# A change to a kernel

A Trainium2 kernel in raw Bass. Each change is traced through the code before it is run; then its result is given, and at the end why.

## The inputs

The reference program's inputs, by name, type and shape:

~~~text
x: float32 [2, 256, 256]
ctx_1024: float32 [2, 4096, 256]
mask_1x1xSxS2_if1: int32 [1, 1, 256, 4096]
mask_SxS2_ff0: float32 [256, 4096]
L0_xattn_Wq: float32 [256, 256]
L0_xattn_bq: float32 [256]
L0_xattn_Wk: float32 [256, 256]
L0_xattn_bk: float32 [256]
L0_xattn_Wv: float32 [256, 256]
L0_xattn_bv: float32 [256]
L0_xattn_Wo: float32 [256, 256]
L0_xattn_bo: float32 [256]
L0_attn_norm_w: float32 [256]
L0_attn_in_w: float32 [1024, 256]
L0_attn_in_b: float32 [1024]
L0_attn_dwa_k: float32 [512, 1, 4]
L0_attn_dwa_b: float32 [512]
L0_attn_A: float32 [512, 16]
L0_attn_Bm: float32 [16, 512]
L0_attn_sym_k: float32 [512, 1, 9]
L0_attn_sym_b: float32 [512]
L0_attn_pw_w: float32 [512, 512]
L0_attn_pw_b: float32 [512]
L0_attn_ha_w: float32 [256, 512]
L0_attn_ha_b: float32 [256]
L0_attn_hb_w: float32 [256, 512]
L0_attn_hb_b: float32 [256]
L0_attn_fuse_w: float32 [512, 512]
L0_attn_fuse_b: float32 [512]
L0_attn_out_w: float32 [256, 512]
L0_attn_out_b: float32 [256]
L0_ffn_ln1_g: float32 [256]
L0_ffn_ln1_b: float32 [256]
L0_ffn_w1: float32 [1024, 256]
L0_ffn_b1: float32 [1024]
L0_ffn_ln2_g: float32 [1024]
L0_ffn_ln2_b: float32 [1024]
L0_ffn_w2: float32 [256, 1024]
L0_ffn_b2: float32 [256]
L1_xattn_Wq: float32 [256, 256]
L1_xattn_bq: float32 [256]
L1_xattn_Wk: float32 [256, 256]
L1_xattn_bk: float32 [256]
L1_xattn_Wv: float32 [256, 256]
L1_xattn_bv: float32 [256]
L1_attn_Wq: float32 [256, 1024]
L1_attn_Wk: float32 [256, 1024]
L1_attn_Wv: float32 [256, 1024]
L1_attn_Wo: float32 [1024, 256]
L1_ffn_expert_embeddings: float32 [8, 256]
L1_ffn_first_linear: float32 [8, 512, 256]
L1_ffn_second_linear: float32 [8, 256, 512]
~~~

## The kernel

This version passes the check below. Parts that the changes do not touch are left out, as marked.

~~~python
import itertools
from contextlib import ExitStack
import numpy as np
import concourse.bass as bass
from concourse import mybir
F32 = mybir.dt.float32
BF16 = mybir.dt.bfloat16
I32 = mybir.dt.int32
ALU = mybir.AluOpType
ACT = mybir.ActivationFunctionType
AX = mybir.AxisListType
P = 128
B, S, S2, D = 2, 256, 4096, 256
T = B * S
TT = T // P
CT = D // P
H, DH = 16, 16
G = 4
GPB = H // G
NG = B * GPB
KC = S2 // P
CH = 512
NCH = S2 // CH
ROWS = 6 * DH
KROWS = ROWS + 3
VW = DH + 1
MASKED = -(2.0 ** 100)
K_PARTS = (0, 0, 0, 1, 1, 2)
Q_PARTS = (0, 1, 2, 0, 1, 0)
# ... lines 30 to 32 left out
TAPS_A, LEFT_A = 4, 1
TAPS_B, LEFT_B = 9, 4
PAD = S + 8
# ... lines 36 to 41 left out
COLS = {"bq": 2, "bk": 2, "in_b": 8, "dwa_b": 4, "sym_b": 4, "pw_b": 4, "ha_b": 2, "hb_b": 2,
        "fuse_b": 4, "norm_w": 2, "dwa_k": 16, "sym_k": 36, "bq1": 2, "bk1": 2}
ROW_NAMES = {"bo": 256, "out_b": 256, "g1": 256, "b1": 256, "w1b": 1024, "g2": 1024, "b2": 1024,
             "w2b": 256, "bv": 256, "bv1": 256}
GROUPS = B * (H // 4)
QUARTERS = 4
# ... lines 48 to 61 stand in the diff
    for name, n in sizes.items():
        out[name] = at
        at += n
    return out, at
COL_AT, N_COLS = offsets(COLS)
# ... lines 67 to 69 left out
def units_by(step):
    return min(UNITS + step + 1 + min(AHEAD, (step + 1) // RAMP), GROUPS * UNITS)
def ring_slots():
    turn = itertools.count()
    keys, values, exps, tops, contexts = {}, {}, {}, {}, {}
    for c in range(ROUNDS):
        for i in range(2):
            if c < NCH:
                keys[0, c, i] = next(turn)
            if c in VALUES_AT:
                values[0, VALUES_AT[c], i] = next(turn)
# ... lines 81 to 108 left out
def build(nc, t):
    ctx = ExitStack()
    with ctx:
        arena = ctx.enter_context(nc.sbuf_tensor("arena", [P, 56960], F32))
        psum = ctx.enter_context(nc.psum_tensor("psum", [P, 8, 512], F32))
        def sem(name):
            return ctx.enter_context(nc.semaphore(name))
        def f32(at, n):
            return arena[:, at:at + n]
        def b16(at, n):
            return arena[:, at:at + n // 2].bitcast(BF16)
        KST = [b16(8192 * i, 16384).rearrange("p (j n) -> p j n", j=G) for i in range(2)]
        CTX = [f32(16384 + 1024 * i, 1024).rearrange("p (c n) -> p c n", c=CT) for i in range(SLOTS)]
# ... lines 122 to 126 left out
        QST = b16(37392, 8192).rearrange("p (h n) -> p h n", h=H)
        PR = [f32(41488 + 1024 * i, 1024) for i in range(4)]
        KPT = [b16(at, 1536).rearrange("p (r n) -> p r n", r=3) for at in (45584, 46352, 47120, 41488, 42256, 43024)]
# ... lines 130 to 133 left out
        at = 50448
        IDENT = f32(at, 128); at += 128
        IDENTB = b16(at, 128); at += 64
        COLT = f32(at, N_COLS); at += N_COLS
# ... lines 138 to 146 left out
        SD = f32(at, 8); at += 8
        FLAGF = f32(at, 4); at += 4
        TABLES = f32(at, 2); at += 2
        FLAG = arena[0:1, at:at + 1].bitcast(I32); at += 1
        ONES = f32(at, 128); at += 128
        AW = f32(at, IT * DS).rearrange("p (t s) -> p t s", t=IT); at += IT * DS
# ... lines 153 to 160 stand in the diff
            return COLT[:, COL_AT[name] + i:COL_AT[name] + i + 1]
        def ring_bank(slot):
            return psum[:, 4 + slot % RING, :]
# ... lines 164 to 187 left out
        VAL = f32(29696, IT * B * PAD).rearrange("p (m b n) -> p m b n", m=IT, b=B)
# ... lines 189 to 200 left out
        UH = [f32(at, 1024).rearrange("p (t f) -> p t f", t=1) for at in (24576, 25600, 53120, 54144)]
# ... lines 202 to 235 left out
        PM = [f32(at, 512).rearrange("p (t n) -> p t n", t=2) for at in (40960, 41472, 46096, 46608)]
        PTM = [f32(at, 512) for at in (41984, 42496, 45072, 45584)]
        HEAD_SCORES = [psum[:, bank, :] for bank in (0, 1, 6, 7)]
# ... lines 239 to 243 left out
        def keys(n, qt):
            return P if causal_head(n) and qt == 0 else S
# ... lines 246 to 263 left out
        at = 52096
# ... lines 265 to 281 left out
        NEGM = f32(at, 4); at += 4
        assert at <= 53120
        kparts = nc.dram_tensor("kparts", [B, 3, D, S2], BF16, kind="Internal").ap()
# ... lines 285 to 296 stand in the diff
        ln_sd = sem("ln_sd")
# ... lines 298 to 304 stand in the diff
        k_copied = sem("k_copied")
        k_split = sem("k_split")
        k_low = sem("k_low")
        k_stored = [sem(f"k_stored{i}") for i in range(PLACES)]
        k_stacked = [[sem(f"k_stacked{i}_{q}") for q in range(QUARTERS)] for i in range(2)]
        ring_filled = sem("ring_filled")
        ring_drained = sem("ring_drained")
        s_ready = sem("s_ready")
        s_maxed = sem("s_maxed")
        m_step = sem("m_step")
        pv_done = sem("pv_done")
        pv_copied = sem("pv_copied")
        norm_step = sem("norm_step")
        out_stored = sem("out_stored")
# ... lines 319 to 334 left out
        """.split()
        on = {name: sem(name) for name in SIGNALS}
        def by_part_of(ap):
# ... lines 338 to 351 stand in the diff
            return t["ctxT"][b].rearrange("(c p) n -> p c n", p=P)[:, :, c * CH:(c + 1) * CH]
# ... lines 353 to 364 stand in the diff
                sp.dma_start(kparts[b, :, f * P:(f + 1) * P, c * CH:(c + 1) * CH].rearrange("r p n -> p r n"),
                             KPT[place(r)]).then_inc(k_stored[place(r)], 16)
            def load_stack(gg, quarter):
                b, g = gg // GPB, gg % GPB
                at = slice(quarter * 2 * CH, (quarter + 1) * 2 * CH)
                for r in range(6):
                    src = kparts[b, K_PARTS[r], g * G * DH:(g + 1) * G * DH, at]
                    sp.dma_start(KST[gg % 2][r:ROWS:6, :, at],
                                 src.rearrange("(j d) n -> d j n", d=DH)).then_inc(k_stacked[gg % 2][quarter], 16)
            def load_ctx(b, c, again):
                n = load_number(b, c, again)
                sp.dma_start(CTX[n % SLOTS], ctx_chunk(b, c)).then_inc(ctx_loaded[n % SLOTS], 16)
            def first_values_done(c):
                sp.wait_ge(ring_drained, VALUE_AT[0, c, 1] + 1)
            def chunks_stored(first):
# ... lines 380 to 402 stand in the diff
                    sp.wait_ge(mask_step, 8)
                    sp.dma_start(arena[ROWS:KROWS, 8192:16384], t["ones"]).then_inc(late_loaded, 16)
                    sp.dma_start(BV, t["rows"][:, ROW_AT["bv"]:ROW_AT["bv"] + 256].broadcast_to((P, 256)))\
                      .then_inc(late_loaded, 16)
# ... lines 407 to 415 stand in the diff
                    chunks_stored(4)
                    load_stack(0, 2)
            chunks_stored(6)
# ... lines 419 to 422 left out
            for c in range(SLOTS):
                first_values_done(c + 2)
                load_ctx(1, c, 0)
            for gg in range(GROUPS - 2):
                for quarter in range(QUARTERS):
                    if gg < 2:
                        c = 4 * gg + quarter
                        for f in range(CT):
                            store_k(1, c, f)
                        sp.wait_ge(ring_drained, KEY_AT[1, c, 1] + 1)
                        if c < 2:
                            load_ctx(1, c + SLOTS, 0)
                        else:
                            load_ctx(1, c - 2, 1)
                    if gg == 3 and quarter < 2:
                        sp.wait_ge(ring_drained, VALUE_AT[1, quarter, 1] + 1)
                        load_ctx(1, quarter + SLOTS, 1)
                    if gg == 2 and quarter == 0:
                        for r in range(3):
                            stored(piece_number(1, 7, 1) - r)
                    sp.wait_ge(pv_done, KC * gg + 8 * (quarter + 1))
                    load_stack(gg + 2, quarter)
            def load(dst, src, name):
                sp.dma_start(dst, src).then_inc(on[name], 16)
# ... lines 447 to 473 left out
            def load_mask(n):
                unit, half = n // 2, n % 2
                if n >= 2:
                    sp.wait_ge(on["e_masked"], 4 * (n - 1))
                qt = unit % 2
                load(MRING[half], t["mask1"][qt * P:(qt + 1) * P, half * 2048:(half + 1) * 2048],
                     f"mask1_loaded{half}")
            for n in range(5):
                load_mask(n)
            sp.wait_ge(on["e_scores"], 16)
            load(CTXK[1], t["ctx"][1].rearrange("(k p) c -> p k c", p=P), "ctxk_loaded1")
            load_mask(5)
            sp.wait_ge(on["x_ready"], 3 * TT)
            for n in range(4):
                at = slice(n * 1024, (n + 1) * 1024)
                load(CTXT[1][:, :, at], by_part_of(t["ctxT"][1])[:, :, at], f"ctxt_loaded{n + 1}")
            for n in range(6, 8):
                load_mask(n)
# ... lines 492 to 507 left out
        def _(pool):
            nc.gpsimd.memset(IDENT, 0.0).then_inc(built, 1)
# ... lines 510 to 513 left out
            for m in (IDENT, IDENTB):
                nc.gpsimd.affine_select(out=m, in_=m, compare_op=ALU.not_equal, fill=1.0, base=0,
                                        pattern=[[-1, P]], channel_multiplier=1).then_inc(built, 1)
            nc.gpsimd.memset(V[:, :, :, DH:VW], 1.0).then_inc(built, 1)
            nc.gpsimd.memset(V_flat[:, KC * H * VW:KC * H * VW + 16], 0.0).then_inc(built, 1)
            def low_part(r):
# ... lines 520 to 531 stand in the diff
            pool.wait_ge(on["c_a_weights"], 2)
            nc.gpsimd.memset(AWK, 0.0).then_inc(on["c_a_weights"], 1)
            nc.gpsimd.memset(ABIAS, 0.0).then_inc(on["c_a_weights"], 1)
            pool.wait_ge(on["c_a_weights"], 4)
# ... lines 536 to 540 left out
            for b in range(B):
# ... lines 542 to 544 left out
            for piece in range(16):
# ... lines 546 to 549 left out
                nc.gpsimd.tensor_tensor(out, out, T2[piece % 2], ALU.add).then_inc(on["f_roped"], 1)
            for n in range(32):
                pool.wait_ge(on["f_inverse"], n + 1)
                part = PM[n % 4][:, 0, 0:keys(n, 0)]
                nc.gpsimd.tensor_scalar(part, part, FRI[:, 2 * n:2 * n + 1], None, ALU.mult)\
# ... lines 555 to 559 left out
        def _(act):
            def load_ctx(c):
                act.dma_start(CTX[c], ctx_chunk(0, c)).then_inc(ctx_loaded[c], 16)
            def load_mask(i):
                qt, half = i // 2, i % 2
                at = slice(half * 2048, (half + 1) * 2048)
                act.dma_start(MASKI[:, qt, at], t["mask"][qt * P:(qt + 1) * P, at]).then_inc(mask_loaded[qt], 16)
# ... lines 567 to 587 stand in the diff
                nc.scalar.activation(KPT[place(r)][:, 0, :], ring_bank(slot), ACT.Identity, bias=bias).then_inc(k_copied, 1)
                nc.scalar.activation(K32[r % 3], ring_bank(slot), ACT.Identity, bias=bias).then_inc(ring_drained, 1)
            def copy_values(b, c, i):
                slot, kc = VALUE_AT[b, c, i], 4 * c + 2 * i
                act.wait_ge(ring_filled, slot + 1)
                nc.scalar.activation(V[:, kc:kc + 2, :, 0:DH],
                                     ring_bank(slot).rearrange("p (o h d) -> p o h d", o=2, h=H),
                                     ACT.Copy).then_inc(ring_drained, 1)
            def copy_tops(gg):
                for pair in range(2):
                    slot, b, j = TOP_AT[gg, pair], gg // GPB, G * (gg % GPB) + 2 * pair
                    act.wait_ge(ring_filled, slot + 1)
                    nc.scalar.activation(QST[ROWS:KROWS, j:j + 2, b * S:(b + 1) * S],
                                         ring_heads(slot)[ROWS:KROWS], ACT.Copy).then_inc(ring_drained, 1)
# ... lines 602 to 614 left out
            def copy_context(gg):
                slot = CONTEXT_AT[gg]
                act.wait_ge(ring_filled, slot + 1)
                if gg:
# ... lines 619 to 625 stand in the diff
                    if c in VALUES_AT:
                        copy_values(0, VALUES_AT[c], i)
            nc.scalar.activation(TABLES[:, 1:2], ONES[:, 0:1], ACT.Exp)
            copy_tops(0)
            for gg in range(GROUPS):
                for m in range(KC // 2):
# ... lines 632 to 635 left out
                    if keys_at(gg, m):
                        copy_keys(1, *keys_at(gg, m))
# ... lines 638 to 646 left out
            def root(first=0, last=TT):
                sqrts[0] += 1
                act.wait_ge(ln_var, sqrts[0])
                nc.scalar.activation(SD[:, first:last], SD[:, 4 + first:4 + last], ACT.Sqrt).then_inc(ln_sd, 1)
            turns = [1]
            def copy_turned(dst, scale=None):
                for c in range(CT):
                    act.wait_ge(ht_psum, CT * turns[0] + c + 1)
                    if scale is None:
                        nc.scalar.activation(dst[:, c, :], psum[:, 6 + c, :], ACT.Copy).then_inc(ht_ready, 1)
                    else:
                        nc.scalar.activation(dst[:, c, :], psum[:, 6 + c, :], ACT.Identity,
                                             scale=col(scale, c)).then_inc(ht_ready, 1)
# ... lines 660 to 728 left out
            def gelus(b):
                for n in range(4 * b, 4 * b + 4):
                    act.wait_ge(on["d_hidden"], n + 1)
                    part = UH[n // 2][:, 0, n % 2 * 512:(n % 2 + 1) * 512]
# ... lines 733 to 742 left out
            def copy_turned_half(b):
                act.wait_ge(ht_psum, CT * (turns[0] + 1))
                nc.scalar.activation(HTE[:, :, batch(b)], psum[:, 7, :].rearrange("p (c n) -> p c n", c=CT), ACT.Copy)\
                  .then_inc(ht_ready, CT)
# ... lines 747 to 815 left out
            def head_exps(n):
# ... lines 817 to 819 left out
                src = PM[n % 4] if causal_head(n) else HEAD_SCORES[n % 4].rearrange("p (t n) -> p t n", t=2)
                for qt in range(2):
                    seen = keys(n, qt)
                    signal(nc.scalar.activation(PM[n % 4][:, qt, 0:seen], src[:, qt, 0:seen], ACT.Exp, scale=-1.0,
# ... lines 824 to 856 left out
        def _(dve):
# ... lines 858 to 865 left out
            nc.vector.tensor_scalar(SD[:, 4:8], mean[:, :, 1], 1e-5, None, ALU.add).then_inc(ln_var, 1)
            dve.wait_ge(ln_sd, 1)
            nc.vector.reciprocal(SD[:, 4:8], SD[:, 0:4]).then_inc(ln_step, 1)
            dve.wait_ge(ln_step, 2 * TT + 1)
# ... lines 870 to 891 stand in the diff
                rest, parts = K32[r % 3], KPT[place(r)]
                idx = 2 * NCH * b + 2 * c + f
                dve.wait_ge(k_copied, idx + 1)
                dve.wait_ge(ring_drained, KEY_AT[b, c, f] + 1)
                nc.vector.tensor_tensor(rest, rest, parts[:, 0, :], ALU.subtract).then_inc(k_split, 1)
                dve.wait_ge(k_split, 2 * idx + 1)
                nc.vector.tensor_copy(parts[:, 1, :], rest).then_inc(k_split, 1)
            def mask_part(i):
                qt, half = i // 4, i % 4
                if half == 0:
                    dve.wait_ge(mask_loaded[qt], 32)
                at = slice(half * 2 * CH, (half + 1) * 2 * CH)
                nc.vector.tensor_scalar(MASKB[:, qt, at], MASKI[:, qt, at], 0.0, MASKED, ALU.is_equal, ALU.mult)\
                  .then_inc(mask_step, 1)
            def row_tops(n):
                g, i = divmod(n, UNITS)
# ... lines 908 to 911 left out
            def split_max(g):
                n = 5 * g
                dve.wait_ge(s_maxed, UNITS * (g + 1))
# ... lines 915 to 927 left out
            def normalise(gg):
                b, g = gg // GPB, gg % GPB
# ... lines 930 to 934 left out
                nc.vector.reciprocal(RINV, turned[:, :, :, DH]).then_inc(norm_step, 1)
                dve.wait_ge(norm_step, n + 1)
                out = CTXN[:, 2 * b:2 * b + 2, G * DH * g:G * DH * (g + 1)].rearrange("p t (j d) -> p t j d", j=G)
                nc.vector.tensor_tensor(out, turned[:, :, :, 0:DH],
                                        RINV.unsqueeze(3).broadcast_to((P, 2, G, DH)), ALU.mult)\
                  .then_inc(norm_step, 1)
                dve.wait_ge(norm_step, n + 2)
                flat = CTXN[:, 2 * b:2 * b + 2, G * DH * g:G * DH * (g + 1)]
                bv = BV[:, G * DH * g:G * DH * (g + 1)].unsqueeze(1).broadcast_to((P, 2, G * DH))
                nc.vector.tensor_tensor(flat, flat, bv, ALU.add).then_inc(norm_step, 1)
# ... lines 945 to 950 left out
            def quantise_weights():
                dve.wait_ge(on["raw_loaded"], 32)
                for n, w in enumerate((W1RAW, W2RAW)):
                    nc.vector.tensor_reduce(WSUM[:, n:n + 1], w, AX.X, ALU.add, apply_absolute_value=True)\
# ... lines 955 to 961 left out
                for n, (w, tw) in enumerate(((W1RAW, TW1), (W2RAW, TW2))):
                    flat = tw.rearrange("p a b -> p (a b)")
                    signal = on["w_quantised"]
                    nc.vector.tensor_scalar(w, w, WSC[:, n:n + 1], ROUND, ALU.mult, ALU.add).then_inc(signal, 1)
                    dve.wait_ge(signal, 3 * n + 1)
                    nc.vector.tensor_scalar(w, w, ROUND, 1.0, ALU.subtract, ALU.min).then_inc(signal, 1)
                    dve.wait_ge(signal, 3 * n + 2)
# ... lines 969 to 988 stand in the diff
                    for _ in range(UNITS_AT.get(c, (0, 0))[i]):
                        row_tops(n)
                        if n == UNITS - 1:
                            split_max(0)
                        n += 1
            for step in range(GROUPS * KC):
                for n in range(units_by(step - 1), units_by(step)):
                    row_tops(n)
                    if n % UNITS == UNITS - 1:
                        split_max(n // UNITS)
# ... lines 999 to 1001 left out
                if k % 2 == 1 and step >= 3:
                    before = divmod(step // 2 - 1, KC // 2)
                    if keys_at(*before):
                        split_keys(1, *keys_at(*before))
# ... lines 1006 to 1009 left out
            def take_root(first=0, last=TT):
                roots[0] += 1
                dve.wait_ge(ln_sd, roots[0])
                mark(nc.vector.reciprocal(SD[:, 4 + first:4 + last], SD[:, first:last]))
                done()
            def ask_root(first, last, factor=1.0, eps=1e-5):
                out, var = SD[:, 4 + first:4 + last], mean[:, first:last, 1]
                if factor == 1.0:
                    ins = nc.vector.tensor_scalar(out, var, eps, None, ALU.add)
                else:
                    ins = nc.vector.tensor_scalar(out, var, factor, eps, ALU.mult, ALU.add)
                ins.then_inc(ln_var, 1)
# ... lines 1022 to 1029 left out
            def add_to_x(name, n, add, first=0, last=TT):
                for i in range(first, last + 1):
                    if i < last:
                        dve.wait_ge(on[name], i + 1)
                        x_ready(add(i))
# ... lines 1035 to 1045 left out
            for i in range(TT):
                centred(HS, X, i).then_inc(h_ready, 1)
            dve.wait_ge(h_ready, 2 * TT)
# ... lines 1049 to 1059 left out
            def gate(b, m):
                dve.wait_ge(on["c_fuse"], IT * b + m + 1)
                nc.vector.scalar_tensor_tensor(out=YG[:, m, batch(b)], in0=psum[:, FUSE_BANKS[b][m], 0:S],
                                               scalar=col("fuse_b", m), in1=GATE[:, m, batch(b)],
                                               op0=ALU.add, op1=ALU.mult).then_inc(on["c_gated"], 1)
# ... lines 1065 to 1067 left out
            for b in range(B):
                for pair in range(2):
                    for k in range(TAPS_B):
                        for m in (2 * pair, 2 * pair + 1):
                            tap = col("sym_k", TAPS_B * m + k)
                            src = VAL[:, m, b, 4 + k - LEFT_B:4 + k - LEFT_B + S]
# ... lines 1074 to 1121 left out
            def hidden(b, n):
                i, at = 2 * b + n // 2, slice(n % 2 * 512, (n % 2 + 1) * 512)
                dve.wait_ge(on["d_up"], 4 * b + n + 1)
                nc.vector.scalar_tensor_tensor(out=UH[i][:, 0, at], in0=psum[:, UP_BANKS[b][n], :],
                                               scalar=OSC[:, i:i + 1], in1=row("w1b")[:, at],
                                               op0=ALU.mult, op1=ALU.add).then_inc(on["d_hidden"], 1)
# ... lines 1128 to 1168 left out
            def centre_for_keys(b):
                for i in (2 * b, 2 * b + 1):
                    centred(HLE, X, i).then_inc(h_ready, 1)
# ... lines 1172 to 1207 left out
            def mask_unit(w, n):
                part = n // 4
                if n % 4 == 0:
                    dve.wait_ge(on[f"mask1_loaded{part}"], 16 * (w + 1))
# ... lines 1212 to 1298 left out
            for i in range(TT):
                centred(HLE, X, i).then_inc(h_ready, 1)
# ... lines 1301 to 1303 left out
            for piece in range(16):
# ... lines 1305 to 1308 left out
                src = psum[:, piece % 8, :].rearrange("p (h d) -> p h d", h=8)
# ... lines 1310 to 1314 left out
                part = on["f_rope_part"]
                nc.vector.tensor_tensor(T2[piece % 2][:, :, 0:DM // 2], src[:, :, DM // 2:DM], lo, ALU.mult)\
                  .then_inc(part, 1)
                nc.vector.tensor_tensor(T2[piece % 2][:, :, DM // 2:DM], src[:, :, 0:DM // 2], hi, ALU.mult)\
                  .then_inc(part, 1)
                nc.vector.tensor_tensor(out, src, c, ALU.mult).then_inc(part, 1)
            causal = const("causal").rearrange("p (t n) -> p t n", t=2)
            def row_maxima(n):
                dve.wait_ge(on["f_scores"], n + 1)
                src = HEAD_SCORES[n % 4].rearrange("p (t n) -> p t n", t=2)
# ... lines 1325 to 1332 left out
                else:
                    nc.vector.tensor_reduce(FMX[:, 2 * n:2 * n + 2], src, AX.X, ALU.min).then_inc(on["f_bias"], 2)
            def scale_exps(n):
# ... lines 1336 to 1338 left out
                part = PM[n % 4][:, 1, :]
# ... lines 1340 to 1372 left out
            for i in range(TT):
                centred(HLE, X, i).then_inc(h_ready, 1)
# ... lines 1375 to 1432 left out
            for i in range(TT):
                dve.wait_ge(on["g_out"], i + 1)
                x_ready(nc.vector.tensor_tensor(X[:, i, :], X[:, i, :], psum[:, 4 + i, 0:256], ALU.add))
        @block.tensor
        def _(pe):
# ... lines 1438 to 1440 left out
            def project_keys(b, c, f):
                slot, n = KEY_AT[b, c, f], load_number(b, c, 0)
                pe.wait_ge(ctx_loaded[n % SLOTS], 16 * (n // SLOTS + 1))
                ring_free(slot)
                for k in range(CT):
                    last = nc.tensor.matmul(ring_bank(slot), WK[:, k, f * P:(f + 1) * P], CTX[n % SLOTS][:, k, :],
                                            start=(k == 0), stop=(k == CT - 1))
                last.then_inc(ring_filled, 1)
            def project_values(b, c, i):
                slot, n = VALUE_AT[b, c, i], load_number(b, c, b)
                pe.wait_ge(ctx_loaded[n % SLOTS], 16 * (n // SLOTS + 1))
                ring_free(slot)
                for v in range(2):
                    for k in range(CT):
                        last = nc.tensor.matmul(ring_bank(slot)[:, v * 256:(v + 1) * 256],
                                                CTX[n % SLOTS][:, k, (2 * i + v) * P:(2 * i + v + 1) * P],
                                                WV[:, k, :], start=(k == 0), stop=(k == CT - 1))
                last.then_inc(ring_filled, 1)
            def scores(n, masked):
                g, i = divmod(n, UNITS)
# ... lines 1461 to 1466 stand in the diff
                for half in range(2):
                    at = slice((2 * quarter + half) * CH, (2 * quarter + half + 1) * CH)
                    out = unit_banks(n)[:, half, :]
                    last = nc.tensor.matmul(out, q, KST[g % 2][0:ROWS, j, at], start=True, stop=not masked,
                                            skip_group_check=True)
                    if masked:
                        last = nc.tensor.matmul(out, IDENTB, MASKB[:, qt, at], start=False, stop=True,
                                                skip_group_check=True)
                last.then_inc(s_ready, 1)
            def turn_max(gg):
                for pair in range(2):
# ... lines 1478 to 1481 left out
                    for m in range(4):
                        last = nc.tensor.matmul(ring_bank(slot)[ROWS:KROWS, m * P:(m + 1) * P],
                                                MPART[:, 4 * pair + m, :], IDENTB, start=True, stop=True)
                    last.then_inc(ring_filled, 1)
            def turned_scores(step, masked):
                gg, kc = divmod(step, KC)
                b, g = divmod(gg, GPB)
# ... lines 1489 to 1491 left out
                for pair in range(2):
                    slot = EXP_AT[step, pair]
                    ring_free(slot)
                    for u in range(2):
                        j = 2 * pair + u
                        last = nc.tensor.matmul(ring_heads(slot)[:, u, :], KST[gg % 2][0:KROWS, j, kc * P:(kc + 1) * P],
                                                QST[0:KROWS, G * g + j, b * S:(b + 1) * S],
                                                start=(u == 0), stop=not masked and u == 1, skip_group_check=True)
                    if masked:
                        for qt in range(2):
                            last = nc.tensor.matmul(ring_heads(slot)[:, :, qt * P:(qt + 1) * P],
                                                    MASKB[:, qt, kc * P:(kc + 1) * P],
                                                    IDENTB.unsqueeze(1).broadcast_to((P, 2, P)),
                                                    start=False, stop=qt == 1, skip_group_check=True)
                    last.then_inc(ring_filled, 1)
            def weigh_values(step):
# ... lines 1508 to 1511 left out
                for j in range(G):
                    at = (kc * H + G * (gg % GPB) + j) * VW
                    last = nc.tensor.matmul(PV[32 * j:32 * (j + 1), :], V_flat[:, at:at + 32],
                                            PR[step % 4][:, j * S:(j + 1) * S], start=(kc == 0), stop=(kc == KC - 1),
                                            skip_group_check=True)
                last.then_inc(pv_done, 1)
            def turn_context(gg):
# ... lines 1519 to 1521 left out
                for qt in range(2):
                    last = nc.tensor.transpose(ring_bank(slot)[:, qt * P:(qt + 1) * P], PVS[:, qt * P:(qt + 1) * P],
                                               IDENT)
                last.then_inc(ring_filled, 1)
            def attend(masked):
                n = 0
                for c in range(BRANCH, ROUNDS):
                    for i in range(2):
                        if c < NCH:
                            project_keys(0, c, i)
# ... lines 1532 to 1539 stand in the diff
                for gg in range(GROUPS):
                    for m in range(KC // 2):
                        if m == KC // 2 - 1 and gg + 1 < GROUPS:
                            turn_max(gg + 1)
# ... lines 1544 to 1547 left out
                        if keys_at(gg, m):
                            project_keys(1, *keys_at(gg, m))
# ... lines 1550 to 1554 left out
                        if values_after(gg, m):
                            project_values(1, *values_after(gg, m))
                        if gg + 1 == GROUPS and m == KC // 4:
                            pe.wait_ge(on["w_summed"], 2)
                            pe.wait_ge(s_maxed, GROUPS * UNITS)
                            nc.tensor.matmul(psum[:, 0, 0:2], ONES, WSUM, start=True, stop=True)\
                              .then_inc(on["w_total"], 1)
                weigh_values(GROUPS * KC - 2)
# ... lines 1563 to 1587 stand in the diff
                for half in range(2):
# ... lines 1589 to 1595 stand in the diff
                pe.wait_ge(ht_ready, CT * turns[0])
                for c in range(CT):
                    for i in range(TT):
                        if c == 0 and sem_ is not None:
                            pe.wait_ge(sem_, need + i + 1)
                        last = nc.tensor.transpose(psum[:, 6 + c, i * P:(i + 1) * P],
                                                   src[:, i, c * P:(c + 1) * P], IDENT)
                    last.then_inc(ht_psum, 1)
                turns[0] += 1
            def turned():
                pe.wait_ge(ht_ready, CT * turns[0])
            def turn_half(src, b, need):
                pe.wait_ge(ht_ready, CT * turns[0])
                for c in range(CT):
                    for i in range(2):
                        if c == 0:
                            pe.wait_ge(h_ready, need + 2 * b + i + 1)
                        last = nc.tensor.transpose(psum[:, 7, c * S + i * P:c * S + (i + 1) * P],
                                                   src[:, 2 * b + i, c * P:(c + 1) * P], IDENT)
                    last.then_inc(ht_psum, 1)
# ... lines 1616 to 1622 left out
            def bias_rows(outs, bias):
                for out in outs:
                    nc.tensor.matmul(out, ONES[0:1, :], bias, start=True, stop=False, skip_group_check=True)
            def linear_rows(out, lhs, weights, biased, name):
                n = len(lhs)
                for k in range(n):
                    last = nc.tensor.matmul(out, lhs[k], weights[:, k, :], start=(k == 0 and not biased),
                                            stop=(k == n - 1), skip_group_check=biased)
# ... lines 1631 to 1633 left out
            def project_in(b):
                for j in range(8):
# ... lines 1636 to 1639 left out
                    linear(psum[:, j, 0:S], WIN, [HTC[:, c, batch(b)] for c in range(CT)], (j + IT) % 8, "c_in")
            def project_hb(b):
                for k in range(IT):
                    pe.wait_ge(on["c_silu"], IT * b + k + 1)
                    for m in range(2):
                        last = nc.tensor.matmul(psum[:, IN_BANKS[b][m], 0:S], WHBPW[:, k, m * P:(m + 1) * P],
                                                SB[:, k, batch(b)], start=(k == 0), stop=(k == IT - 1),
                                                skip_group_check=True)
                        if k == IT - 1:
                            last.then_inc(on["c_hb"], 1)
            def convolve_a(b):
                for m in range(IT):
                    for k in range(TAPS_A):
                        src = VAL[:, m, b, 4 + k - LEFT_A:4 + k - LEFT_A + S]
                        last = nc.tensor.matmul(psum[32 * k:32 * k + 32, 0, 0:S], AWK[:, m, k, :], src,
                                                start=(m == 0), stop=(m == IT - 1), tile_position=(0, 32 * k),
                                                skip_group_check=True)
# ... lines 1657 to 1710 left out
            def mix():
# ... lines 1712 to 1722 left out
                for k in range(IT):
                    for g in range(4):
                        last = nc.tensor.matmul(psum[32 * g:32 * g + 32, 4, 0:256], BMT[:, k, :], WHA[:, k, :],
                                                start=(k == 0), stop=(k == IT - 1), tile_position=(0, 32 * g),
                                                skip_group_check=True)
# ... lines 1728 to 1958 left out
            def weigh_heads(pair):
# ... lines 1960 to 1963 left out
                for k in range(2):
                    for j in range(2):
# ... lines 1966 to 1968 left out
                        last = nc.tensor.matmul(psum[p0:p0 + DM, 4 + pair % 2, q0:S],
                                                VTM[:, 2 * b + k, h * DM:(h + 1) * DM],
                                                PTM[n % 4][:, k * S:(k + 1) * S - q0], start=(k == 0), stop=(k == 1),
                                                skip_group_check=True)
# ... lines 1973 to 2065 left out
def layout(inputs):
    a = {k: np.asarray(v) for k, v in inputs.items()}
    cols = {"bq": a["L0_xattn_bq"], "bk": a["L0_xattn_bk"], "in_b": a["L0_attn_in_b"],
# ... lines 2069 to 2107 left out
~~~

## The check

Each version is built for the chip and then run in the instruction-level simulator with its race detector on. The run must end, and the outputs must be finite and agree with the reference within bounds. A version can fail by a data race, a semaphore race, a deadlock, NaN or inf, wrong values, a read of memory that it has not written, or a refusal by the build. The simulator fills memory that was never written with NaN and refuses most reads of bytes that still belong to an earlier tile.

## Change 1, to the kernel above

~~~diff
--- before.py
+++ after.py
@@ -48,14 +48,13 @@
 UNITS = 8 * QUARTERS
 RING = 3
 SLOTS = 6
-BRANCH = 3
-EARLY = 2
+BRANCH = 4
 PLACES = 6
 AHEAD = 6
 RAMP = 5
-VALUES_AT = {3: 0, 4: 1, 5: 2, 6: 3, 8: 4, 9: 5, 10: 6, 11: 7}
-ROUNDS = 12
-UNITS_AT = {4: (2, 2), 5: (3, 3), 6: (3, 3), 7: (2, 2), 8: (2, 2), 10: (3, 3), 11: (2, 0)}
+VALUES_AT = {3: 0, 4: 1, 5: 2, 6: 3, 7: 4, 8: 5, 9: 6, 10: 7}
+ROUNDS = 11
+UNITS_AT = {4: (2, 2), 5: (3, 3), 6: (3, 3), 7: (3, 3), 8: (2, 2), 9: (3, 3)}
 CONSTS = {"upper": P, "slots": CAP, "experts": E, "cos": 2 * DM, "sin": 2 * DM, "causal": 2 * S}
 def offsets(sizes):
     at, out = 0, {}
@@ -153,8 +152,8 @@
         assert at <= 52096, at
         MASKI = arena[:, 8192:8192 + 8192].bitcast(I32).rearrange("p (t n) -> p t n", t=2)
         HN = f32(43792, 1024).rearrange("p (t c) -> p t c", t=TT)
-        HT = f32(0, 1024).rearrange("p (c n) -> p c n", c=CT)
-        WQ = f32(37392, 512).rearrange("p (c f) -> p c f", c=CT)
+        HT = [f32(at, 512) for at in (44816, 24064)]
+        WQ = f32(53120, 512).rearrange("p (c f) -> p c f", c=CT)
         WK = f32(52096, 512).rearrange("p (c f) -> p c f", c=CT)
         WV = f32(52608, 512).rearrange("p (c f) -> p c f", c=CT)
         def col(name, i):
@@ -285,12 +284,12 @@
         qparts = nc.dram_tensor("qparts", [3, D, T], BF16, kind="Internal").ap()
         x_loaded = sem("x_loaded")
         cols_loaded = sem("cols_loaded")
-        wqv_loaded = sem("wqv_loaded")
+        wq_loaded = sem("wq_loaded")
+        wv_loaded = sem("wv_loaded")
         wk_loaded = sem("wk_loaded")
         late_loaded = sem("late_loaded")
         mask_loaded = [sem(f"mask_loaded{i}") for i in range(2)]
         built = sem("built")
-        mask_counted = sem("mask_counted")
         mask_step = sem("mask_step")
         ln_step = sem("ln_step")
         ln_var = sem("ln_var")
@@ -298,7 +297,7 @@
         h_ready = sem("h_ready")
         ht_psum = sem("ht_psum")
         ht_ready = sem("ht_ready")
-        q_psum = sem("q_psum")
+        first_psum = sem("first_psum")
         q_split = sem("q_split")
         q_stacked = sem("q_stacked")
         ctx_loaded = [sem(f"ctx_loaded{i}") for i in range(SLOTS)]
@@ -338,14 +337,19 @@
             return ap.rearrange("(c p) n -> p c n", p=P)
         block = ctx.enter_context(nc.Block())
         def piece_number(b, c, f):
-            return 2 * NCH * b + 2 * c + f + (CT if b or c >= EARLY else 0)
-        def query_piece(f):
-            return 2 * EARLY + f
+            return 2 * NCH * b + 2 * c + f + (2 if b else min(c, 2))
+        def query_piece(b):
+            return 2 + 3 * b
         def place(r):
             first = CT + 2 * NCH
             return r % PLACES if r < first else (r - first) % 3
         def turn_at(r):
             return sum(place(n) == place(r) for n in range(r + 1))
+        def stores_by(r):
+            queries = sum(query_piece(b) <= r and place(query_piece(b)) == place(r) for b in range(B))
+            return 16 * (turn_at(r) + 2 * queries)
+        def stores_ahead(r):
+            return stores_by(max(n for n in range(r) if place(n) == place(r)))
         def load_number(b, c, again):
             return c + NCH * (b + again)
         def ctx_chunk(b, c):
@@ -353,12 +357,15 @@
         @block.sync
         def _(sp):
             sp.dma_start(WK, t["wkT"].rearrange("(c p) f -> p c f", p=P)).then_inc(wk_loaded, 16)
+            sp.dma_start(COLT, t["cols"]).then_inc(cols_loaded, 16)
             sp.dma_start(X, t["x"].rearrange("(t p) c -> p t c", p=P)).then_inc(x_loaded, 16)
-            sp.dma_start(COLT, t["cols"]).then_inc(cols_loaded, 16)
-            sp.dma_start(WQ, t["wqT"].rearrange("(c p) f -> p c f", p=P)).then_inc(wqv_loaded, 16)
-            sp.dma_start(WV, t["wvT"].rearrange("(c p) f -> p c f", p=P)).then_inc(wqv_loaded, 16)
+            sp.dma_start(WQ, t["wqT"].rearrange("(c p) f -> p c f", p=P)).then_inc(wq_loaded, 16)
+            sp.dma_start(WV, t["wvT"].rearrange("(c p) f -> p c f", p=P)).then_inc(wv_loaded, 16)
+            for c in range(3, SLOTS):
+                sp.dma_start(CTX[c], ctx_chunk(0, c)).then_inc(ctx_loaded[c], 16)
+            sp.dma_start(arena[ROWS:KROWS, 0:8192], t["ones"]).then_inc(q_stacked, 16)
             def stored(r):
-                sp.wait_ge(k_stored[place(r)], 16 * turn_at(r))
+                sp.wait_ge(k_stored[place(r)], stores_by(r))
             def store_k(b, c, f):
                 r = piece_number(b, c, f)
                 sp.wait_ge(k_low, r + 1)
@@ -380,23 +387,30 @@
                 for c in (first, first + 1):
                     for f in range(CT):
                         stored(piece_number(0, c, f))
-            for c in range(EARLY):
-                for f in range(CT):
-                    store_k(0, c, f)
+            def store_queries(b):
+                r = query_piece(b)
+                sp.wait_ge(k_low, r + 1)
+                parts = KPT[place(r)].rearrange("p r (f n) -> p r f n", f=CT)
+                for part in range(3):
+                    sp.dma_start(qparts[part, :, b * S:(b + 1) * S].rearrange("(f p) n -> p f n", p=P), parts[:, part])\
+                      .then_inc(k_stored[place(r)], 16)
+            def load_queries(b):
+                r = query_piece(b)
+                stored(r)
+                for r in range(6):
+                    src = qparts[Q_PARTS[r], :, b * S:(b + 1) * S]
+                    sp.dma_start(QST[r:ROWS:6, :, b * S:(b + 1) * S], src.rearrange("(h d) n -> d h n", d=DH))\
+                      .then_inc(q_stacked, 16)
             for f in range(CT):
-                r = query_piece(f)
-                sp.wait_ge(k_low, r + 1)
-                sp.dma_start(qparts[:, f * P:(f + 1) * P, :].rearrange("r p n -> p r n"), KPT[place(r)])\
-                  .then_inc(k_stored[place(r)], 16)
-            sp.dma_start(arena[ROWS:KROWS, 0:8192], t["ones"]).then_inc(q_stacked, 16)
+                store_k(0, 0, f)
+            store_queries(0)
+            for f in range(CT):
+                store_k(0, 1, f)
+            load_queries(0)
             chunks_stored(0)
             load_stack(0, 0)
-            for f in range(CT):
-                stored(query_piece(f))
-            for r in range(6):
-                sp.dma_start(QST[r:ROWS:6, :, :], qparts[Q_PARTS[r]].rearrange("(h d) n -> d h n", d=DH))\
-                  .then_inc(q_stacked, 16)
-            for c in range(EARLY, NCH):
+            store_queries(1)
+            for c in range(2, NCH):
                 for f in range(CT):
                     store_k(0, c, f)
                 if c == 3:
@@ -407,9 +421,10 @@
                     sp.dma_start(AW, t["A"].rearrange("(t p) s -> p t s", p=P)).then_inc(on["bm_loaded"], 16)
                     chunks_stored(2)
                     load_stack(0, 1)
-                if c == 4:
                     first_values_done(0)
                     load_ctx(0, 6, 0)
+                if c == 4:
+                    load_queries(1)
                 if c == 5:
                     first_values_done(1)
                     load_ctx(0, 7, 0)
@@ -520,12 +535,12 @@
                 rest, parts = K32[r % 3], KPT[place(r)]
                 nc.gpsimd.tensor_tensor(parts[:, 2, :], rest, parts[:, 1, :], ALU.subtract).then_inc(k_low, 1)
             for idx in range(4 * NCH):
+                b, c, f = idx // (2 * NCH), idx // 2 % NCH, idx % 2
                 pool.wait_ge(k_split, 2 * (idx + 1))
-                low_part(idx if idx < CT * EARLY else idx + CT)
-                if idx == CT * EARLY - 1:
-                    for f in range(CT):
-                        pool.wait_ge(q_split, 4 * (f + 1))
-                        low_part(query_piece(f))
+                low_part(piece_number(b, c, f))
+                if idx in (1, 3):
+                    pool.wait_ge(q_split, 5 * (c + 1))
+                    low_part(query_piece(c))
             pool.wait_ge(pv_done, NG * KC)
             nc.gpsimd.memset(VAL[:, :, :, 0:4], 0.0).then_inc(on["c_a_weights"], 1)
             nc.gpsimd.memset(VAL[:, :, :, S + 4:PAD], 0.0).then_inc(on["c_a_weights"], 1)
@@ -567,21 +582,15 @@
             load_ctx(0)
             load_ctx(1)
             load_ctx(2)
-            load_mask(0)
-            load_mask(1)
+            for i in range(4):
+                load_mask(i)
             act.wait_ge(built, 3)
             nc.scalar.activation(TABLES[:, 0:1], ONES[:, 0:1], ACT.Sqrt)
-            act.wait_ge(ln_var, 1)
-            nc.scalar.activation(SD[:, 0:4], SD[:, 4:8], ACT.Sqrt).then_inc(ln_sd, 1)
-            load_mask(2)
-            load_mask(3)
-            for c in range(3, SLOTS):
-                load_ctx(c)
             def copy_keys(b, c, f):
                 slot, r = KEY_AT[b, c, f], piece_number(b, c, f)
                 act.wait_ge(ring_filled, slot + 1)
                 if turn_at(r) > 1:
-                    act.wait_ge(k_stored[place(r)], 16 * (turn_at(r) - 1))
+                    act.wait_ge(k_stored[place(r)], stores_ahead(r))
                 if r >= 3:
                     act.wait_ge(k_low, r - 2)
                 bias = COLT[:, COL_AT["bk"] + f:COL_AT["bk"] + f + 1]
@@ -619,7 +628,11 @@
                     act.wait_ge(norm_step, 3 * gg)
                 nc.scalar.activation(CTXS, ring_bank(slot)[:, 0:256], ACT.Copy).then_inc(ring_drained, 1)
             act.wait_ge(cols_loaded, 16)
-            for c in range(ROUNDS):
+            copy_keys(0, 0, 0)
+            copy_keys(0, 0, 1)
+            act.wait_ge(ln_var, 1)
+            nc.scalar.activation(SD[:, 0:4], SD[:, 4:8], ACT.Sqrt).then_inc(ln_sd, 1)
+            for c in range(1, ROUNDS):
                 for i in range(2):
                     if c < NCH:
                         copy_keys(0, c, i)
@@ -870,22 +883,24 @@
             for i in range(TT):
                 nc.vector.tensor_scalar(HN[:, i, :], X[:, i, :], MV[:, 2 * i:2 * i + 1], SD[:, 4 + i:5 + i],
                                         ALU.subtract, ALU.mult).then_inc(h_ready, 1)
-            def copy_turned_x():
-                for c in range(CT):
-                    dve.wait_ge(ht_psum, c + 1)
-                    nc.vector.tensor_copy(HT[:, c, :], psum[:, 2 + c, :]).then_inc(ht_ready, 1)
-            def split_queries(f):
-                n, r = 4 * f, query_piece(f)
+            def copy_turned_x(b):
+                dve.wait_ge(ht_psum, b + 1)
+                nc.vector.tensor_copy(HT[b], psum[:, 2 + b, :]).then_inc(ht_ready, 1)
+            def split_queries(b):
+                n, r = 5 * b, query_piece(b)
                 rest, parts = K32[r % 3], KPT[place(r)]
-                dve.wait_ge(k_low, r - 2)
-                dve.wait_ge(q_psum, f + 1)
-                nc.vector.tensor_scalar(rest, psum[:, f, :], COLT[:, COL_AT["bq"] + f:COL_AT["bq"] + f + 1],
-                                        DH ** -0.5, ALU.add, ALU.mult).then_inc(q_split, 1)
-                dve.wait_ge(q_split, n + 1)
+                if r >= 3:
+                    dve.wait_ge(k_low, r - 2)
+                dve.wait_ge(first_psum, b + 1)
+                for f in range(CT):
+                    at = slice(f * S, (f + 1) * S)
+                    nc.vector.tensor_scalar(rest[:, at], psum[:, b, at], COLT[:, COL_AT["bq"] + f:COL_AT["bq"] + f + 1],
+                                            DH ** -0.5, ALU.add, ALU.mult).then_inc(q_split, 1)
+                dve.wait_ge(q_split, n + 2)
                 nc.vector.tensor_copy(parts[:, 0, :], rest).then_inc(q_split, 1)
-                dve.wait_ge(q_split, n + 2)
+                dve.wait_ge(q_split, n + 3)
                 nc.vector.tensor_tensor(rest, rest, parts[:, 0, :], ALU.subtract).then_inc(q_split, 1)
-                dve.wait_ge(q_split, n + 3)
+                dve.wait_ge(q_split, n + 4)
                 nc.vector.tensor_copy(parts[:, 1, :], rest).then_inc(q_split, 1)
             def split_keys(b, c, f):
                 r = piece_number(b, c, f)
@@ -969,20 +984,27 @@
                     nc.vector.tensor_scalar(flat, w, -1.0, None, ALU.max).then_inc(signal, 1)
             n = 0
             dve.wait_ge(cols_loaded, 16)
-            for c in range(EARLY):
-                for i in range(2):
-                    split_keys(0, c, i)
-                if c == 0:
-                    copy_turned_x()
-            for i in range(8):
+            copy_turned_x(0)
+            split_keys(0, 0, 0)
+            split_keys(0, 0, 1)
+            split_queries(0)
+            copy_turned_x(1)
+            split_keys(0, 1, 0)
+            split_keys(0, 1, 1)
+            for i in range(4):
                 mask_part(i)
-            split_queries(0)
-            dve.wait_ge(mask_counted, 1)
+            split_queries(1)
+            split_keys(0, 2, 0)
+            split_keys(0, 2, 1)
+            for i in range(4, 8):
+                mask_part(i)
+            split_keys(0, 3, 0)
+            dve.wait_ge(first_psum, 3)
             nc.vector.tensor_reduce(FLAGF[0:1, 0:1], psum[0:1, 2, :], AX.X, ALU.min).then_inc(mask_step, 1)
             dve.wait_ge(mask_step, 9)
             nc.vector.tensor_scalar(FLAG, FLAGF[0:1, 0:1], 0.0, None, ALU.is_lt).then_inc(mask_step, 1)
-            split_queries(1)
-            for c in range(EARLY, ROUNDS):
+            split_keys(0, 3, 1)
+            for c in range(BRANCH, ROUNDS):
                 for i in range(2):
                     if c < NCH:
                         split_keys(0, c, i)
@@ -1461,6 +1483,8 @@
                 quarter, j, qt, b = i // 8, i % 8 // 2, i % 2, g // GPB
                 if n >= 2:
                     pe.wait_ge(s_maxed, n - 1)
+                if n % (GPB * UNITS) == 0:
+                    pe.wait_ge(q_stacked, 16 + 96 * (b + 1))
                 if i % 8 == 0:
                     pe.wait_ge(k_stacked[g % 2][quarter], 96 * (g // 2 + 1))
                 q = QST[0:ROWS, G * (g % GPB) + j, b * S + qt * P:b * S + (qt + 1) * P]
@@ -1532,8 +1556,6 @@
                         if c in VALUES_AT:
                             project_values(0, VALUES_AT[c], i)
                         for _ in range(UNITS_AT.get(c, (0, 0))[i]):
-                            if n == 0:
-                                pe.wait_ge(q_stacked, 112)
                             scores(n, masked)
                             n += 1
                 turn_max(0)
@@ -1563,25 +1585,37 @@
                 weigh_values(GROUPS * KC - 1)
                 turn_context(GROUPS - 1)
             pe.wait_ge(wk_loaded, 16)
-            for c in range(EARLY):
+            def turn_x(b):
+                for c in range(CT):
+                    for i in range(2):
+                        pe.wait_ge(h_ready, 2 * b + i + 1)
+                        last = nc.tensor.transpose(psum[:, 2 + b, c * S + i * P:c * S + (i + 1) * P],
+                                                   HN[:, 2 * b + i, c * P:(c + 1) * P], IDENT)
+                last.then_inc(ht_psum, 1)
+            def project_queries_of(b):
+                pe.wait_ge(ht_ready, b + 1)
                 for f in range(CT):
-                    project_keys(0, c, f)
+                    for c in range(CT):
+                        last = nc.tensor.matmul(psum[:, b, f * S:(f + 1) * S], WQ[:, c, f * P:(f + 1) * P],
+                                                HT[b][:, c * S:(c + 1) * S], start=(c == 0), stop=(c == CT - 1),
+                                                skip_group_check=True)
+                last.then_inc(first_psum, 1)
+            project_keys(0, 0, 0)
+            project_keys(0, 0, 1)
+            project_keys(0, 1, 0)
             pe.wait_ge(built, 6)
-            for c in range(CT):
-                for i in range(TT):
-                    pe.wait_ge(h_ready, i + 1)
-                    last = nc.tensor.transpose(psum[:, 2 + c, i * P:(i + 1) * P], HN[:, i, c * P:(c + 1) * P],
-                                               IDENT)
-                last.then_inc(ht_psum, 1)
-            pe.wait_ge(wqv_loaded, 32)
-            pe.wait_ge(ht_ready, CT)
-            for f in range(CT):
-                for c in range(CT):
-                    last = nc.tensor.matmul(psum[:, f, :], WQ[:, c, f * P:(f + 1) * P], HT[:, c, :],
-                                            start=(c == 0), stop=(c == CT - 1))
-                last.then_inc(q_psum, 1)
-            for f in range(CT):
-                project_keys(0, EARLY, f)
+            turn_x(0)
+            turn_x(1)
+            project_keys(0, 1, 1)
+            pe.wait_ge(wq_loaded, 16)
+            project_queries_of(0)
+            project_keys(0, 2, 0)
+            project_keys(0, 2, 1)
+            project_queries_of(1)
+            project_keys(0, 3, 0)
+            pe.wait_ge(wv_loaded, 16)
+            project_values(0, 0, 0)
+            project_keys(0, 3, 1)
             pe.wait_ge(built, 8)
             for i in range(8):
                 pe.wait_ge(mask_step, i + 1)
@@ -1589,7 +1623,8 @@
                     at = slice((2 * (i % 4) + half) * CH, (2 * (i % 4) + half + 1) * CH)
                     last = nc.tensor.matmul(psum[0:2, 2, :], ONESB2, MASKB[:, i // 4, at],
                                             start=(i + half == 0), stop=(i + half == 8), skip_group_check=True)
-            last.then_inc(mask_counted, 1)
+            last.then_inc(first_psum, 1)
+            project_values(0, 0, 1)
             pe.wait_ge(mask_step, 10)
             turns = [1]
             def turn(src, need, sem_=None):
~~~

### Trace

1. The diff, in order.
 - Constants: BRANCH 4, EARLY gone, ROUNDS 11, new VALUES_AT and UNITS_AT.
 - HT becomes two 512-word tiles at 44816 and 24064. WQ moves to 53120.
 - Semaphores: wqv_loaded splits into wq_loaded and wv_loaded. mask_counted and q_psum give way to first_psum.
 - Piece numbering changes, and stores_by and stores_ahead are new.
 - SP: ones and CTX 3..5 load early. Query stores and loads go per batch. load_ctx(0,6) moves into c == 3.
 - Pool: low_part order. ACT: mask loads up front, Sqrt after two key copies. DVE: per-batch splits in a new order. PE: per-batch turn and projection, two value projections before attend, q_stacked wait moved into scores.

2. Piece numbers. Batch 0: c=0 gives 0,1; c=1 gives 2+f+1 = 3,4; c=2 gives 6,7; c=7 gives 16,17. Queries are 2 and 5. Batch 1 starts at 16+2 = 18, equal to `first = CT + 2 * NCH` = 18. No number repeats. Pool: idx 0,1 give pieces 0,1, then `low_part(query_piece(0))` = 2; idx 2,3 give 3,4, then 5; idx 4 gives 6. So k_low = r+1 means piece r is done.

3. q_split: two `tensor_scalar`, then copy, subtract, copy make 5. Waits n+2, n+3, n+4 with n = 5b, and Pool's `5 * (c + 1)`, are 5 and 10. The counts agree.

4. Does reuse of KPT and K32 wait for enough? A query piece is stored by three DMAs, 48 in all.
 - r=6: previous piece 0, wait 16.
 - r=8: previous piece 2, stores_by(2) = 16*(1+2) = 48.
 - r=11: previous piece 5, wait 48.
 - r=14: previous piece 8, wait 64.
 - r=20: place 2, previous piece 14, wait 80.
 - r=33: place 0 has had 9 turns, 144.

 K32: copy_keys waits k_low r-2, meaning piece r-3 is done. split_queries(1), r=5, waits 3, which covers piece 2. split_queries(0) writes K32[2] first of all. Each reuse has its wait.

5. Can a wait on k_stored[5] be met by the wrong DMA? load_queries(1) runs after store_k(0,4,1), piece 11, also place 5, and waits 48. ACT already waited 48 before it wrote piece 11, and SP reached that store through k_low 12. The 48 is therefore present before the new increment starts.

6. Can scores(0)'s wait of q_stacked 112 be filled by batch 1's loads while a batch 0 load is in flight? The Trainium skill's DMA page warns that two DMAs sharing a semaphore can fill a count early. Seven DMAs (ones and six rows) give 16+96 = 112. Batch 1's six follow store_k(0,4,1), which waits k_low 12. That needs project_keys(0,4,1), which PE issues in c=4, i=1. UNITS_AT[4] = (2,2), so scores(0) with its wait stands in i=0, ahead of it on PE. Batch 1's increments follow the wait. n=128 waits 208, every issued load. No mixing is possible.

7. Ring slots. ring_slots gives keys 0..5 for c<3, then key(3,0)=6, value(0,0)=7, key(3,1)=8, value(0,1)=9. PE's order before attend is exactly that, and so is ACT's. attend and DVE start at c=4. Keys end at c=7, values at c=10.

8. Start-up, for a cycle.
 - PE fills slots 0..2 freely, turns X, and K(0,1,1) needs ring_drained 1. ACT makes its first two copies before it waits ln_var.
 - DVE finishes the norm, and copy_turned_x(0) needs only turn_x(0).
 - project_queries_of(0) needs ht_ready 1; split_queries(0) follows.
 - K(0,2,1), slot 5, needs drained 3, ACT's piece 3, which needs k_low 1. project_queries_of(1) then runs.
 - Slots 7 and 8 need drained 5 and 6, pieces 6 and 7, needing k_low 4 and 5 and the first stores. None depends on masks.
 - The mask count needs mask parts 4..7, after split_keys(0,2,1): drained 6.
 - DVE's split_keys(0,3,0) needs piece 8: k_low 6, from query 5, already split, and k_stored[2] = 48, stored early by SP.
 - Slot 9 needs drained 7, that same copy. FLAG then gives mask_step 10.

 The chain goes forward throughout.

9. SP at c=3: mask_step 8, chunks 2 and 3, then `first_values_done(0)`, drained 10, which PE supplies before attend. CTX[0] is free then, since chunk 0's keys and values have been read. Piece 11 needs k_stored[5] at 48, and store_queries(1) stands before the loop. Units: 4, 10, 16, 22, 26, 32. Unit 8 (c=5) needs quarter 1, issued at c=3. Unit 16 (c=7) needs quarter 2, issued at c=5. Unit 24 (c=8) needs chunks 6 and 7, whose keys end at c=7. Total 32 = UNITS, so split_max(0) fires. No wait depends on later work.

10. PSUM. turn_x uses banks 2 and 3, queries banks 0 and 1, the ring 4..6. Mask counting rewrites bank 2 after PE's own ht_ready 1 wait, so DVE has left it. DVE's reads of banks 0 and 1 precede mask_step 10, which PE awaits before attend. In project_queries_of the f=1 group's start clears written-bits over the bank, but f=0 has finished; bits, not data, are cleared, as the skill's PSUM page has it. The order of the groups is sound.

11. Layout. turn_x puts c at c*S, HT keeps it, and the product sits at f*S. `"p r (f n) -> p r f n"` splits 512 into 2 by 256, and the destination `"(f p) n -> p f n"` matches [128, 2, 256]. load_queries gives [16,16,256] on both sides, after stored(2) = 48.

12. Memory. HN ends at 44816 and HT[0] at 45328, below KPT at 45584. KPT[5] ends at 43792, where HN begins. PR[3] covers HT[0], but its exps come after PE's scores. Ones go to rows 96..98 of KST[0], which HT no longer occupies; load_stack takes rows 0..95. CTX 3..5 are unused slots. WV ends at 53120, WQ at 53632, inside 56960. HT[1] at 24064 lies past CTX's end of 22528; the allocations there are left out, so its early neighbour cannot be read off. A tenant written between copy_turned_x(1) and project_queries_of(1), or one whose contents are already wanted, would matter. No printed line shows one.

13. Removed waits. copy_turned_x formerly raised ht_ready to 2; two batches still do, so `CT * turns[0]` = 2 holds. WQ and WV each keep a wait before their first read. The Sqrt table warm-up and the second Sqrt still wait built and ln_var. DVE waits first_psum 3 in place of mask_counted, incremented by the last mask matmul.

14. Weighing. No printed line shows a fault. The riskiest new accesses are the split QST loads sharing q_stacked, closed by `sp.wait_ge(k_low, r + 1)` for piece 11, and HT[1], whose neighbours are out of sight. Forecast: the version should pass, with a data race or wrong values over HT[1] the main remaining risk.

Verdict before the run: it passes the check (chance of passing: 82 in 100).

### Result

The version passed the check. It also gave the right result on a Trainium2 chip.

## Why change 1 passed

A near version failed with a semaphore race:

~~~text
SemaphoreRace: Activation (I-737) waits for semaphore $130 k_stored2 >= 16, which can be met by SP (I-66) (incremented it to 16) and also by SP (I-68) (incremented it to 48): on hardware the wait may pass after either.
~~~

From that version to this one:

~~~diff
--- before.py
+++ after.py
@@ -346,4 +346,9 @@
         def turn_at(r):
             return sum(place(n) == place(r) for n in range(r + 1))
+        def stores_by(r):
+            queries = sum(query_piece(b) <= r and place(query_piece(b)) == place(r) for b in range(B))
+            return 16 * (turn_at(r) + 2 * queries)
+        def stores_ahead(r):
+            return stores_by(max(n for n in range(r) if place(n) == place(r)))
         def load_number(b, c, again):
             return c + NCH * (b + again)
@@ -361,5 +366,5 @@
             sp.dma_start(arena[ROWS:KROWS, 0:8192], t["ones"]).then_inc(q_stacked, 16)
             def stored(r):
-                sp.wait_ge(k_stored[place(r)], 16 * turn_at(r))
+                sp.wait_ge(k_stored[place(r)], stores_by(r))
             def store_k(b, c, f):
                 r = piece_number(b, c, f)
@@ -392,5 +397,5 @@
             def load_queries(b):
                 r = query_piece(b)
-                sp.wait_ge(k_stored[place(r)], 48)
+                stored(r)
                 for r in range(6):
                     src = qparts[Q_PARTS[r], :, b * S:(b + 1) * S]
@@ -586,5 +591,5 @@
                 act.wait_ge(ring_filled, slot + 1)
                 if turn_at(r) > 1:
-                    act.wait_ge(k_stored[place(r)], 16 * (turn_at(r) - 1))
+                    act.wait_ge(k_stored[place(r)], stores_ahead(r))
                 if r >= 3:
                     act.wait_ge(k_low, r - 2)
~~~

The easiest break was reuse of a piece buffer that had held a query. `store_queries` sends one `KPT` slot to DRAM by three DMAs, each adding 16 to one `k_stored`, where the kernel before the change used one DMA per query piece, so that `16 * (turn_at(r) - 1)` counted every store.

The near version kept that formula. For r = 8, place 2, second turn, it gives 16, the value in the message: "k_stored2 >= 16", which SP's I-66 meets at 16 and I-68 at 48. By this arithmetic the wait is likely that of `copy_keys(0, 3, 0)`.

`stores_ahead(8)` finds piece 2 and returns stores_by(2) = 16 * (1 + 2) = 48, so ACT overwrites `KPT[2]` only after all three stores. `stored(8)` likewise becomes 64; the old 32 was already passed by the 48 of piece 2, so chunk 3 could be taken as stored before it was. That second effect was not run.

The deciding rule lies behind the message: where DMAs increment one semaphore, an increment that a `>=` wait did not count must be ordered after the wait or after the increments that the wait counted. The Trainium skill's DMA page gives the hardware ground: DMAs in flight on one semaphore fill a count between them, and only the full total shows all data landed. On a chip the early wait could let ACT overwrite bytes still being stored; not run.

The trace in hindsight. The forecast was right. Step 4 decided it: r = 6 waits 16, r = 8 and r = 11 wait 48, r = 14 waits 64, r = 20 waits 80, all recounted. Step 4 is false at its end: "r=33: place 0 has had 9 turns, 144"; the stores ahead of piece 33 are those of 0, 6, 12, 18, 21, 24, 27 and 30, eight, so the wait is 128. Step 14 put the chief risk on `q_stacked` and HT[1], not on the `k_stored` count that broke the near version. Step 12 rested on left-out neighbours of 24064; the pass, in simulator and on the chip, showed no fault there. Steps 7 to 10 leaned on unprinted lines, `ring_free` and `unit_banks` among them.

To carry over. When one buffer's store is split into several DMAs on a shared semaphore, recount every wait on that semaphore for reuse and for completion, including those of later tenants of the same slot.
